# A change to a kernel

A Trainium2 kernel in raw Bass. Each change is traced through the code before it is run; then its result is given, and at the end why.

## The inputs

From the reference program:

~~~python
kernel_name = 'mk_cond_seq_d2_seqx_r4_622d43'
~~~

The reference program's inputs, by name, type and shape:

~~~text
x: float32 [8, 256, 512]
itok_B_17_1546: int32 [8]
itok_B_1_2: int32 [8]
_lenS: int32 [8]
L0_cond_Wq: float32 [512, 512]
L0_cond_Wk: float32 [512, 512]
L0_cond_Wv: float32 [512, 512]
L0_cond_Wp: float32 [512, 512]
L0_cond_bp: float32 [512]
L0_cond_cW1: float32 [512, 2048]
L0_cond_cb1: float32 [2048]
L0_cond_cW2: float32 [2048, 512]
L0_cond_cb2: float32 [512]
L0_cond_mW1: float32 [1024, 2048]
L0_cond_mb1: float32 [2048]
L0_cond_mW2: float32 [2048, 512]
L0_cond_mb2: float32 [512]
L1_cond_W_down: float32 [3, 512, 256]
L1_cond_b_down: float32 [3, 256]
L1_cond_W_up: float32 [3, 256, 512]
L1_cond_b_up: float32 [3, 512]
L1_cond_ln_w: float32 [3, 512]
L1_cond_ln_b: float32 [3, 512]
~~~

## The kernel

This version passes the check below. Parts that the changes do not touch are left out, as marked.

~~~python
from contextlib import ExitStack
import concourse.bass as bass
from concourse import mybir
F32 = mybir.dt.float32
F32R = mybir.dt.float32r
I32 = mybir.dt.int32
ACT = mybir.ActivationFunctionType
ALU = mybir.AluOpType
AX_X = mybir.AxisListType.X
P = 128
LN_EPS = 1e-5
KB = 1024
def build(nc, x, codes, experts, Wq, Wk, Wv, Wp, bp, cW1, cb1, cW2, cb2, mW1, mb1, mW2, mb2,
          W_down, b_down, W_up, b_up, ln_w, ln_b, out):
    B, T, V = x.shape
    H = cW1.shape[1]
    E, _, BN = W_down.shape
    SEQ = 2
    TB = SEQ * T
    NB = B // SEQ
    NBAT = NB // 2
    KT = V // P
    TT = TB // P
    TS = T // P
    MT = BN // P
    SCALE = float(V) ** -0.5
    NQ = H // (2 * P)
    QB = 3 * NQ
    RB = 2 * NQ
    EW = KT * BN
    x_rows = x.rearrange("b t v -> (b t) v")
    out_rows = out.rearrange("b t v -> (b t) v")
    cw1 = cW1.rearrange("(k p) n -> p k n", p=P)
    mw1 = mW1.rearrange("(k p) n -> p k n", p=P)
    cw2 = cW2.rearrange("(c p) n -> p c n", p=P)
    mw2 = mW2.rearrange("(c p) n -> p c n", p=P)
    square = [w.rearrange("(k p) n -> p k n", p=P) for w in (Wq, Wk, Wv, Wp)]
    down_v = W_down.rearrange("e (k p) n -> p (e k) n", p=P)
    up_v = W_up.rearrange("e (k p) n -> p (e k) n", p=P)
    bdown_v = b_down.rearrange("e (m p) -> (e m) p", p=P)
    row_of = lambda a: a.rearrange("(o b) -> o b", o=1)
    ln_v = (b_up, ln_w, ln_b)
    proj_hi = nc.dram_tensor("proj_hi", (P, 2, KT * V), F32, kind="Internal").ap()
    proj_lo = nc.dram_tensor("proj_lo", (P, 2, KT * V), F32, kind="Internal").ap()
    pre_d = nc.dram_tensor("pre_d", (NQ, P, 4 * TB), F32, kind="Internal").ap()
    xt_d = nc.dram_tensor("xt_d", (2, P, KT * TB), F32, kind="Internal").ap()
    BIAS = ((bp, V), (cb1, H), (cb2, V), (mb1, H), (mb2, V))
    offs, at_row = [], 0
    for _, n in BIAS:
        offs.append(at_row)
        at_row += n // P
    NROW = at_row
    BP, CB1, CB2, MB1, MB2 = offs
    with ExitStack() as ctx:
        sb = lambda name, shape, dt=F32: ctx.enter_context(nc.sbuf_tensor(name, shape, dt))
        sem = lambda name: ctx.enter_context(nc.semaphore(name))
        arena = sb("arena", [P, 220 * 256])
        base = nc.sbuf_base - 220 * KB
        at = lambda name, off, shape, dt=F32: nc.alloc_sbuf_tensor_at(name, shape, dt, offset=base + off)
        X0, Y0, W1H, S0, W1R, W2R, SB0, ACC0, R0 = (k * KB for k in (0, 56, 112, 140, 144, 152, 160, 184, 200))
        ident = sb("ident", [P, P])
# ... lines 62 to 94 left out
        w2_raw = at("w2_raw", W2R, [P, 2, 2, V])
        sbc = at("sbc", SB0, [P, 3, 4, TB])
        acc = at("acc", ACC0, [P, KT, 2 * TB])
        xf = at("xf", R0, [P, 2, KT, TB])
# ... lines 99 to 135 left out
        def ln_row(pp, s, i):
            if pp == 0:
                return ln_a[:, s, i, :]
            r = 3 * s + i
            return ln_b1[:, r, :] if r < 4 else ln_b2[:, r - 4, :]
        def z_tile(pp, t):
            if pp:
                return acc[:, t, 0:TB]
            return z_a[:, t, :] if t < 3 else z_b[:, 0, :]
        ps = [ctx.enter_context(nc.psum_tensor(f"bank{i}", [P, 512], F32)) for i in range(8)]
        wq_in, wk_in, wv_in = ([sem(f"w{w}_in{t}") for t in range(KT)] for w in "qkv")
# ... lines 147 to 152 left out
        e_in = [sem(f"e_in{s}") for s in range(2)]
        pre_in = [sem(f"pre_in{s}") for s in range(3)]
        pre_out = [sem(f"pre_out{s}") for s in range(3)]
        ln_in = [sem(f"ln_in{s}") for s in range(2)]
        stored = [sem(f"stored{s}") for s in range(2)]
# ... lines 158 to 164 left out
        wtr_lo, wp_l, fold_lo, x_l, y_l, v_l, pT_l, w1_l1, w1_l2, w2_l, e_l, xp_l, h3_l, t_lo = (
            sem(n) for n in ("wtr_lo", "wp_l", "fold_lo", "x_l", "y_l", "v_l", "pT_l", "w1_l1", "w1_l2", "w2_l",
                             "e_l", "xp_l", "h3_l", "t_lo"))
        s1_done, s2_done, s5_done, c11_done, c12_done, c22_done, c21_done = (sem(n) for n in (
            "s1_done", "s2_done", "s5_done", "c11_done", "c12_done", "c22_done", "c21_done"))
        g_done = {k: sem(f"g{k}_done") for k in ("11", "12", "22", "21")}
        hid_h = {k: sem(f"hid_h{k}") for k in ("11", "12", "22", "21")}
        hid_l = {k: sem(f"hid_l{k}") for k in ("11", "12", "22", "21")}
        s_step, t_step, evac, resid_done, clip_done = (sem(n) for n in (
            "s_step", "t_step", "evac", "resid_done", "clip_done"))
        consts, iotas, ident_ready, bias_ready, ids_step, ids_ready, cb_step = (sem(n) for n in (
            "consts", "iotas", "ident_ready", "bias_ready", "ids_step", "ids_ready", "cb_step"))
        max_done, nmax_done, rinv_done, probs_done = (sem(n) for n in (
            "max_done", "nmax_done", "rinv_done", "probs_done"))
        z_sum, st_done, ag_done, ve_done, rstd_done, z_cent, z_done = (sem(n) for n in (
            "z_sum", "st_done", "ag_done", "ve_done", "rstd_done", "z_cent", "z_done"))
        phase_of = lambda i: i // NQ
        quad = lambda b, i: QB * b + i
        has_l2 = lambda i: 0 <= i < QB and phase_of(i) != 1
        l2_of = lambda b, i: RB * b + (i if i < NQ else i - NQ)
        T_ORDER = ("B11", "B21", "T1", "T2", "T3", "B22", "T4")
        T_NO = {n: k for k, n in enumerate(T_ORDER)}
        W_NO = {n: k for k, n in enumerate(("A11", "A12", "S1", "S2", "A22", "S3", "S4"))}
        TILE = {"11": (0, 0, 0), "12": (0, 1, 1), "22": (1, 1, 2), "21": (1, 0, 3)}
        def mm3(dst, w_h, w_l, a_h, a_l, start, stop, **kw):
            nc.tensor.matmul(dst, w_l, a_h, start=start, stop=False, **kw)
            nc.tensor.matmul(dst, w_h, a_h, start=False, stop=False, **kw)
            return nc.tensor.matmul(dst, w_h, a_l, start=False, stop=stop, **kw)
        def pe_prologue(pe):
            pe.wait_ge(ident_ready, 1)
            for i, (src, landed, bank0) in enumerate(((wq_raw, wq_in, 0), (wk_raw, wk_in, 4), (wv_raw, wv_in, 0))):
                if i == 2:
                    pe.wait_ge(wtr_lo, KT)
                for t in range(KT):
                    pe.wait_ge(landed[t], 16)
                    for k in range(KT):
                        last = nc.tensor.transpose(ps[bank0 + k][:, t * P:(t + 1) * P],
                                                   src[:, t, k * P:(k + 1) * P], ident[:, :])
                        if t == KT - 1:
                            last.then_inc(wtr_mm, 1)
            for m in range(KT):
                for k in range(KT):
                    if m == 0:
                        pe.wait_ge(wtr_lo, KT + k + 1)
                    last = mm3(ps[4 + m][:, :], wt_hi[0][:, k, m * P:(m + 1) * P], wt_lo[0][:, k, m * P:(m + 1) * P],
                               wt_hi[1][:, k, :], wt_lo[1][:, k, :], k == 0, k == KT - 1)
                last.then_inc(fold_mm, 1)
            pe.wait_ge(wtr_lo, 3 * KT)
            pe.wait_ge(wp_l, 1)
            for m in range(KT):
                for k in range(KT):
                    last = mm3(ps[m][:, :], wt_hi[2][:, k, m * P:(m + 1) * P], wt_lo[2][:, k, m * P:(m + 1) * P],
                               wp_hi[:, k, :], wp_lo[:, k, :], k == 0, k == KT - 1)
                last.then_inc(fold_mm, 1)
            pe.wait_ge(fold_lo, 1)
            pe.wait_ge(bias_in, 16 * len(BIAS))
            nc.tensor.transpose(ps[4][:, 0:NROW], bias_rows[0:NROW, :], ident[0:NROW, 0:NROW])
            pe.wait_ge(bd_in, 16 * B)
            for b in range(B):
                last = nc.tensor.transpose(ps[4][:, 64 + MT * b:64 + MT * (b + 1)],
                                           bd_rows[0:MT, b * P:(b + 1) * P], ident[0:MT, 0:MT])
            last.then_inc(bias_mm, 1)
        def pe_tr(pe, n, bank0):
            pe.wait_ge(x_in, 16 * (n + 1))
            for k in range(KT):
                if n % 2:
                    pe.wait_ge(y_l, 4 * (n - 1) + k + 1)
                elif n:
                    pe.wait_ge(c21_done, QB * (n // 2))
                else:
                    pe.wait_ge(fold_lo, KT + k + 1)
                for t in range(TT):
# ... lines 237 to 239 left out
        def pe_y(pe, n):
            b, i = divmod(n, 2)
            if i == 0:
                if b:
                    pe.wait_ge(aw_in[0], 32)
                    pe.wait_ge(evac, 8 * RB * b)
                    pe.wait_ge(c11_done, QB * b)
                    pe.wait_ge(c12_done, QB * b)
                else:
                    pe.wait_ge(fold_lo, KT)
                    pe.wait_ge(bias_ready, 2)
# ... lines 251 to 260 left out
        def pe_scores(pe, n):
            i = n % 2
            pe.wait_ge(y_l, 4 * n + 4)
            for t in range(TT):
                if i == 0:
                    pe.wait_ge(x_l, 4 * (n + 1) + t + 1)
                else:
                    pe.wait_ge(exp_done, 4 * (n - 1) + t + 1)
                seq = slice(t // TS * T, (t // TS + 1) * T)
# ... lines 270 to 289 left out
        def pe_probs_T(pe, n):
            i = n % 2
            for b in range(SEQ):
                pe.wait_ge(exp_done, 4 * (n + 1 - i) + 2 * i + b + 1)
                pe.wait_ge(probs_done, TT * n + (b + 1) * TS)
                for u in range(TS):
                    for s in range(TS):
                        last = nc.tensor.transpose(ps[2 * i + b][:, u * T + s * P:u * T + (s + 1) * P],
                                                   probs[:, i, b * TS + s, u * P:(u + 1) * P], ident[:, :])
                last.then_inc(pT_mm, 1)
# ... lines 300 to 348 left out
                def residual(t):
                    if pp and t >= 2:
                        pe.wait_ge(h3_l, 2 * n + 2)
                    for k in range(KT):
                        nc.tensor.matmul(ps[4 * pp + t][:, k * P:(k + 1) * P],
                                         acc[:, k, pp * TB + t * P:pp * TB + (t + 1) * P], ident[:, :],
                                         start=k == 0, stop=True, skip_group_check=True)
                def product(t):
                    s, tok = t // TS, slice(t * P, (t + 1) * P)
                    for m in range(MT):
                        w = slice(EW + m * V, EW + (m + 1) * V)
                        last = mm3(ps[4 * pp + t][:, :], h3_hi[:, m, tok], h3_lo[:, m, tok], e_hi[:, s, w],
                                   e_lo[:, s, w], False, True, skip_group_check=True)
                    last.then_inc(up_mm, 1)
# ... lines 363 to 377 left out
        def pe_mlp(pe, b):
            def l1(i, bank, w, t, start):
                hi, lo = (tc_hi, tc_lo) if phase_of(i) == 2 else (ta_hi, ta_lo)
                which = phase_of(i) // 2
                if i in (0, 1, 2 * NQ, 2 * NQ + 1):
                    pe.wait_ge(t_lo, 14 * b + 7 * which + T_NO[t] + 1)
                for k in range(2):
                    last = mm3(ps[3 * (i % 2) + bank][:, :], w1_hi[:, i % 2, W_NO[w], k, :],
                               w1_lo[:, i % 2, W_NO[w], k, :], hi[:, T_NO[t], k, :], lo[:, T_NO[t], k, :],
                               start and k == 0, k == 1, skip_group_check=True)
                return last
            def first(i, which):
                g = quad(b, i)
                if which == 1:
                    pe.wait_ge(w1_l1, 3 * g + 2)
                    if i >= 2:
                        pe.wait_ge(c21_done, g - 1)
                    elif b == 0:
                        pe.wait_ge(ao_done, 8)
                    else:
                        pe.wait_ge(z_sum, 4 * (i + 1))
                    l1(i, 0, "A11", "B11", True).then_inc(p1_mm, 1)
                elif which == 2:
                    if i >= 2:
                        pe.wait_ge(c11_done, g - 1)
                    l1(i, 1, "A12", "B21", True).then_inc(p2_mm, 1)
                elif which == 5:
                    pe.wait_ge(w1_l1, 3 * g + 3)
                    if i >= 2:
                        pe.wait_ge(c12_done, g - 1)
                    l1(i, 2, "S1", "T1", True).then_inc(p5_mm, 1)
                else:
                    pe.wait_ge(s1_done, g + 1)
                    l1(i, 0, "S2", "T2", False).then_inc(p6_mm, 1)
            def second(i, which):
                g = quad(b, i)
                if which == 7:
                    pe.wait_ge(w1_l2, 2 * g + 2)
                    pe.wait_ge(s2_done, g + 1)
                    l1(i, 0, "S3", "T3", False).then_inc(p7_mm, 1)
                elif which == 4:
                    pe.wait_ge(c22_done, g + 1)
                    l1(i, 0, "A22", "T4", False).then_inc(p4_mm, 1)
                else:
                    pe.wait_ge(s5_done, g + 1)
                    l1(i, 2, "S4", "B22", False).then_inc(p3_mm, 1)
            def l2(i, k):
                r = l2_of(b, i)
                reg, slot = phase_of(i) // 2, r % 2
                t, j = divmod(k, KT)
                if k == 0:
                    pe.wait_ge(w2_l, r + 1)
                    pe.wait_ge(hid_l["11"], r + 1)
                    pe.wait_ge(hid_l["21"], r + 1)
                elif k == KT:
                    pe.wait_ge(hid_l["12"], r + 1)
                    pe.wait_ge(hid_l["22"], r + 1)
                if 8 * (r - RB * b) + k >= 2:
                    pe.wait_ge(evac, 8 * r + k - 1)
                elif b:
                    pe.wait_ge(z_sum, 8)
                else:
                    pe.wait_ge(ao_done, 8)
                for c in range(2):
                    w = slice(j * P, (j + 1) * P)
                    last = mm3(ps[6 + k % 2][:, :], w2_hi[reg][:, slot, c, w], w2_lo[reg][:, slot, c, w],
                               hid_hi[reg][:, slot, c, t, :], hid_lo[reg][:, slot, c, t, :], c == 0, c == 1)
                last.then_inc(l2_mm, 1)
            for it in range(QB + 2):
                new, old, dn = it < QB, 0 <= it - 1 < QB, has_l2(it - 2)
                if it == QB + 1 and b + 1 < NBAT:
                    pe_tr(pe, 2 * b + 2, 0)
                for step, which in enumerate((1, 2, 7, 5, 6, 4, 3)):
                    if which in (1, 2, 5, 6):
                        if new:
                            first(it, which)
                    elif old:
                        second(it - 1, which)
                    if dn:
                        l2(it - 2, step)
                if dn:
                    l2(it - 2, 7)
        def pe_program(pe):
            pe_prologue(pe)
            for b in range(NBAT):
                pe_attention(pe, b)
                if b:
                    pe_expert(pe, b - 1)
                pe_mlp(pe, b)
            pe_expert(pe, NBAT - 1)
        def act_copy(dst, src):
            return nc.scalar.activation(dst, src, ACT.Copy)
        def raw_blocks(i):
            raw = w1_raw[:, i % 2, :, :]
            return raw[:, 0:2, 0:P], raw[:, 2:4, 0:P], raw[:, 0:2, P:2 * P], raw[:, 2:4, P:2 * P]
        def act_w1_first(act, b, i, part):
            g = quad(b, i)
            a11, a12, _, _ = raw_blocks(i)
            if part == 0:
                act.wait_ge(w1_in[i % 2], 16 * (g // 2) + 16)
                if i >= 2:
                    act.wait_ge(p6_mm, g - 1)
                elif i == 0:
                    act.wait_ge(pv_mm, 8 * b + 8)
                elif b:
                    act.wait_ge(stored[0], 64 * b)
                    act.wait_ge(h3_l, 4 * b)
                act_copy(w1_hi[:, i % 2, 0, :, :], a11).then_inc(w1_h1, 1)
                act_copy(w1_hi[:, i % 2, 1, :, :], a12).then_inc(w1_h1, 1)
            else:
                act.wait_ge(s_step, 4 * g + 3)
                act_copy(w1_hi[:, i % 2, 2:4, :, :], s_f[:, 0:2, :, :]).then_inc(w1_h1, 1)
        def act_w1_second(act, b, i):
            g = quad(b, i)
            if i >= 2:
                act.wait_ge(p3_mm, g - 1)
            act_copy(w1_hi[:, i % 2, 4, :, :], raw_blocks(i)[3]).then_inc(w1_h2, 1)
            act.wait_ge(s_step, 4 * g + 4)
            act_copy(w1_hi[:, i % 2, 5:7, :, :], s_f[:, 2:4, :, :]).then_inc(w1_h2, 1)
        def act_w2(act, b, i):
            r = l2_of(b, i)
            act.wait_ge(w2_in[r % 2], 16 * (r // 2) + 16)
            if r % RB >= 2:
                act.wait_ge(l2_mm, 8 * (r - 1))
            if i >= NQ:
                act.wait_ge(p3_mm, quad(b, 2 * NQ))
            act_copy(w2_hi[phase_of(i) // 2][:, r % 2, :, :], w2_raw[:, r % 2, :, :]).then_inc(w2_h, 1)
        def act_slot_free(act, b, i, key):
            j = i - 3
            if j < 0:
                act.wait_ge(t_lo, 14 * b + 7)
                if i == 2 and b:
                    act.wait_ge(z_done, 8 * b)
            elif phase_of(j) == 1:
                act.wait_ge(pre_out[j % 3], 16 * pre_count(b, j))
            else:
                act.wait_ge(hid_l[key], l2_of(b, j) + 1)
        def act_s(act, b, i, which):
            g = quad(b, i)
            landed, bank, tile, key, done = {1: (p1_mm, 0, 0, "11", s1_done), 2: (p6_mm, 0, 1, "12", s2_done),
                                             5: (p5_mm, 2, 2, "22", s5_done)}[which]
            act_slot_free(act, b, i, key)
            act.wait_ge(landed, g + 1)
            act_copy(sbc[:, i % 3, tile, :], ps[3 * (i % 2) + bank][:, :]).then_inc(done, 1)
        def act_c21_copy(act, b, i):
            act_slot_free(act, b, i, "21")
            act.wait_ge(p4_mm, quad(b, i) + 1)
            act_copy(sbc[:, i % 3, 3, :], ps[3 * (i % 2)][:, :]).then_inc(c21_done, 1)
        def act_gelu(act, b, i, key):
            g, r = quad(b, i), l2_of(b, i)
            c, t, tile = TILE[key]
            col = (MB1 if phase_of(i) else CB1) + 2 * (i % NQ) + c
            kw = dict(bias=bias[:, col:col + 1])
            dst = sbc[:, i % 3, tile, :]
            if key == "21" and phase_of(i) == 0:
                act_slot_free(act, b, i, key)
                act.wait_ge(p4_mm, g + 1)
                last = nc.scalar.activation(dst, ps[3 * (i % 2)][:, :], ACT.Gelu, **kw)
                last.then_inc(c21_done, 1)
                act.wait_ge(c21_done, g + 1)
                return
            act.wait_ge({"11": c11_done, "12": c12_done, "22": c22_done, "21": c21_done}[key], g + 1)
            nc.scalar.activation(dst, dst, ACT.Gelu, **kw).then_inc(g_done[key], 1)
        def act_hid(act, b, i, key):
            r = l2_of(b, i)
            c, t, tile = TILE[key]
            reg = phase_of(i) // 2
            if key != "21" or reg:
                act.wait_ge(g_done[key], gelu_count(b, i, key))
            if r % NQ >= 2:
                act.wait_ge(l2_mm, 8 * (r - 2) + 4 + 4 * t)
            elif reg:
                act.wait_ge(p3_mm, quad(b, 2 * NQ))
            elif r == 0:
                act.wait_ge(proj_out, 64)
            act_copy(hid_hi[reg][:, r % 2, c, t, :], sbc[:, i % 3, tile, :]).then_inc(hid_h[key], 1)
        gelu_count = lambda b, i, key: l2_of(b, i) + 1 if key != "21" else NQ * b + (i - 2 * NQ) + 1
        pre_count = lambda b, i: sum(1 for q in range(NQ, 2 * NQ) if q % 3 == i % 3) * b + sum(
            1 for q in range(NQ, i + 1) if q % 3 == i % 3)
        def t_source(which, name):
            if which == 0:
                return ao[:, int(name[2]) - 1, 2 * (int(name[1]) - 1):2 * int(name[1]), :]
            tok = int(name[2]) - 1
            return acc[:, 2 * (int(name[1]) - 1):2 * int(name[1]), tok * TB:(tok + 1) * TB]
        T_SLOT = {"T1": 0, "T2": 1, "T3": 0, "T4": 0}
        T_STEP = {"T1": 1, "T2": 2, "T3": 3, "T4": 4}
        def t_value(which, name):
            return t_source(which, name) if name[0] == "B" else t_f[:, T_SLOT[name], :, :]
        def act_t(act, b, which, name):
            hi = tc_hi if which else ta_hi
            if name[0] == "T":
                act.wait_ge(t_step, 8 * b + 4 * which + T_STEP[name])
            elif which:
                act.wait_ge(evac, 8 * (RB * b + NQ))
            else:
                act.wait_ge(ao_done, 8 * b + 4 * int(name[2]))
            act_copy(hi[:, T_NO[name], :, :], t_value(which, name)).then_inc(t_hi, 1)
        def act_x(act, n):
            for k in range(KT):
                act.wait_ge(tr_mm, 4 * n + k + 1)
                if n % 2 == 0 and n and k == 0:
                    act.wait_ge(l2_mm, 8 * (RB * (n // 2) - 1))
                    act.wait_ge(resid_done, n)
                act_copy(xf[:, n % 2, k, :], ps[k][:, :])
                act_copy(x_hi[:, n % 2, k, :], ps[k][:, :]).then_inc(x_h, 1)
        def act_tiles(act, landed, n0, bank0, dst, done):
            for k in range(4):
                act.wait_ge(landed, n0 + k + 1)
                act_copy(dst(k), ps[bank0 + k][:, :]).then_inc(done, 1)
        def act_exps(act, n):
            i = n % 2
            for t in range(TT):
                act.wait_ge(nmax_done, TT * n + t + 1)
                nc.scalar.activation(probs[:, i, t, :], ps[t][:, 0:T], ACT.Exp, bias=nmx[:, t:t + 1], scale=SCALE,
                                     accum_out=rsum[:, t:t + 1]).then_inc(exp_done, 1)
        def act_probs_T(act, n):
            i = n % 2
            for b in range(SEQ):
                act.wait_ge(pT_mm, 2 * n + b + 1)
                act_copy(pT_hi[i][:, b, :], ps[2 * i + b][:, :]).then_inc(pT_h, 1)
        def act_ao(act, n, bank0):
            for e in range(KT):
                act.wait_ge(pv_mm, 4 * n + e + 1)
                nc.scalar.activation(ao[:, n % 2, e, :], ps[bank0 + e][:, :], ACT.Identity,
                                     bias=bias[:, BP + e:BP + e + 1]).then_inc(ao_done, 1)
        def act_expert_piece(act, bb, k):
            n = 8 * bb + k
            pp, part, s = k // 4, k // 2 % 2, k % 2
            act.wait_ge(e_in[k % 2], 16 * (n // 2) + 16)
            if pp:
                act.wait_ge((down_mm, up_mm)[part], (2, 4)[part] * (2 * bb + 1))
            elif bb + 1 < NBAT:
                act.wait_ge(v_mm, 8 * (bb + 2))
            else:
                act.wait_ge(p3_mm, QB * NBAT)
            act_copy(e_hi[:, s, part * EW:(part + 1) * EW], e_raw[:, k % 2, :]).then_inc(e_h, 1)
        def act_xp(act, n):
            bb, pp = divmod(n, 2)
            for j in range(KT):
                act.wait_ge(clip_done, 4 * n + j + 1)
                if j == 0:
                    if pp:
                        act.wait_ge(down_mm, 2 * n)
                    elif bb + 1 < NBAT:
                        act.wait_ge(s_mm, 8 * (bb + 2))
                act_copy(xp_hi[:, j, :], acc[:, j, pp * TB:(pp + 1) * TB]).then_inc(xp_h, 1)
# ... lines 624 to 637 left out
        def act_mlp(act, b, tail):
            cms_t = {10: ("B11", "B21"), 11: ("T1",), 12: ("T2", "T3"), 13: ("B22",), 14: ("T4",)}
            for it in range(QB + 2):
                new, old = it < QB, 0 <= it - 1 < QB
                ph, pph = phase_of(it), phase_of(it - 1)
# ... lines 643 to 674 left out
        def act_prologue(act):
            act.dma_start(exp_i[:, :], row_of(experts)).then_inc(experts_in, 16)
            act_tiles(act, wtr_mm, 0, 0, lambda k: wt_hi[0][:, k, :], wtr_hi)
            for (src, n), off in zip(BIAS, offs):
                act.dma_start(bias_rows[off:off + n // P, :], src.rearrange("(r p) -> r p", p=P)).then_inc(bias_in, 16)
            act_tiles(act, wtr_mm, KT, 4, lambda k: wt_hi[1][:, k, :], wtr_hi)
            act_tiles(act, wtr_mm, 2 * KT, 0, lambda k: wt_hi[2][:, k, :], wtr_hi)
            act.wait_ge(wp_in, 16)
            act_copy(wp_hi[:, :, :], wp_raw[:, :, :]).then_inc(wp_h, 1)
            for slot, bank0 in ((0, 4), (1, 0)):
                act_tiles(act, fold_mm, slot * KT, bank0,
                          lambda k: aw_hi[slot][:, k * V:(k + 1) * V], fold_hi)
# ... lines 687 to 728 left out
        def act_expert_last(act):
            bb = NBAT - 1
            for k in range(4):
                act_expert_piece(act, bb, k)
            act_xp(act, 2 * bb)
            act_down(act, 2 * bb)
            act_expert_piece(act, bb, 4)
            act_expert_piece(act, bb, 5)
            act_xp(act, 2 * bb + 1)
            act_expert_piece(act, bb, 6)
            act_expert_piece(act, bb, 7)
            act_down(act, 2 * bb + 1)
        def act_program(act):
            act_prologue(act)
            for b in range(NBAT):
                act_attention(act, b)
                act_mlp(act, b, b + 1 < NBAT)
            act_expert_last(act)
        sub = lambda dst, a, hi: nc.vector.tensor_tensor(dst, a, hi.bitcast(F32), ALU.subtract)
        def dve_tiles(dve, hi_sem, n0, bank0, hi, lo, lo_sem):
            for k in range(4):
                dve.wait_ge(hi_sem, n0 + k + 1)
                sub(lo(k), ps[bank0 + k][:, :], hi(k)).then_inc(lo_sem, 1)
        def dve_s(dve, b, i):
            g = quad(b, i)
            a11, a12, a21, a22 = raw_blocks(i)
            if i == 0:
# ... lines 756 to 765 left out
            nc.vector.tensor_tensor(s_f[:, 3, :, :], a12, s_f[:, 1, :, :], ALU.subtract).then_inc(s_step, 1)
        def dve_w1_first(dve, b, i):
            g = quad(b, i)
            a11, a12, _, _ = raw_blocks(i)
            dve.wait_ge(w1_h1, 3 * g + 1)
            sub(w1_lo[:, i % 2, 0, :, :], a11, w1_hi[:, i % 2, 0, :, :]).then_inc(w1_l1, 1)
            dve.wait_ge(w1_h1, 3 * g + 2)
            sub(w1_lo[:, i % 2, 1, :, :], a12, w1_hi[:, i % 2, 1, :, :]).then_inc(w1_l1, 1)
            dve.wait_ge(w1_h1, 3 * g + 3)
            sub(w1_lo[:, i % 2, 2:4, :, :], s_f[:, 0:2, :, :], w1_hi[:, i % 2, 2:4, :, :]).then_inc(w1_l1, 1)
        def dve_w1_second(dve, b, i):
            g = quad(b, i)
            dve.wait_ge(w1_h2, 2 * g + 1)
            sub(w1_lo[:, i % 2, 4, :, :], raw_blocks(i)[3], w1_hi[:, i % 2, 4, :, :]).then_inc(w1_l2, 1)
            dve.wait_ge(w1_h2, 2 * g + 2)
            sub(w1_lo[:, i % 2, 5:7, :, :], s_f[:, 2:4, :, :], w1_hi[:, i % 2, 5:7, :, :]).then_inc(w1_l2, 1)
        def dve_w2(dve, b, i):
            r = l2_of(b, i)
            reg = phase_of(i) // 2
            dve.wait_ge(w2_h, r + 1)
            sub(w2_lo[reg][:, r % 2, :, :], w2_raw[:, r % 2, :, :], w2_hi[reg][:, r % 2, :, :]).then_inc(w2_l, 1)
        def dve_s_pre(dve, b, i, which):
            g = quad(b, i)
            landed, bank, tile, done = {1: (p1_mm, 0, 0, s1_done), 2: (p6_mm, 0, 1, s2_done),
                                        5: (p5_mm, 2, 2, s5_done)}[which]
            dve.wait_ge(pre_in[i % 3], 16 * in_count(b, i))
            dve.wait_ge(landed, g + 1)
            dst = sbc[:, i % 3, tile, :]
            nc.vector.tensor_tensor(dst, ps[3 * (i % 2) + bank][:, :], dst, ALU.add).then_inc(done, 1)
        in_count = lambda b, i: sum(1 for q in range(2 * NQ, QB) if q % 3 == i % 3) * b + sum(
            1 for q in range(2 * NQ, i + 1) if q % 3 == i % 3)
        def dve_c21_pre(dve, b, i):
            dve.wait_ge(p4_mm, quad(b, i) + 1)
            dst = sbc[:, i % 3, 3, :]
            nc.vector.tensor_tensor(dst, ps[3 * (i % 2)][:, :], dst, ALU.add).then_inc(c21_done, 1)
        def dve_c(dve, b, i, key):
            g = quad(b, i)
            first, landed, bank, tile, done = {"11": (s1_done, p2_mm, 1, 0, c11_done),
                                               "22": (s5_done, p7_mm, 0, 2, c22_done),
                                               "12": (s2_done, p3_mm, 2, 1, c12_done)}[key]
            dve.wait_ge(first, g + 1)
            dve.wait_ge(landed, g + 1)
            dst = sbc[:, i % 3, tile, :]
            nc.vector.tensor_tensor(dst, ps[3 * (i % 2) + bank][:, :], dst, ALU.add).then_inc(done, 1)
        def dve_hid(dve, b, i, key):
            r = l2_of(b, i)
            c, t, tile = TILE[key]
            reg = phase_of(i) // 2
            dve.wait_ge(hid_h[key], r + 1)
            sub(hid_lo[reg][:, r % 2, c, t, :], sbc[:, i % 3, tile, :], hid_hi[reg][:, r % 2, c, t, :])\
                .then_inc(hid_l[key], 1)
        def dve_evac(dve, b, i, k):
            r = l2_of(b, i)
            t, j = divmod(k, KT)
            bank = ps[6 + k % 2]
# ... lines 821 to 829 left out
            dve.wait_ge(evac, 8 * r + k - 7)
            if r % RB == NQ and k == 0:
                dve.wait_ge(resid_done, 2 * b + 2)
            if r % RB == RB - 1:
                nc.vector.scalar_tensor_tensor(out=dst, in0=bank[:, :], scalar=bias[:, MB2 + j:MB2 + j + 1], in1=dst,
                                               op0=ALU.add, op1=ALU.add).then_inc(evac, 1)
            else:
                nc.vector.tensor_tensor(dst, bank[:, :], dst, ALU.add).then_inc(evac, 1)
        def dve_t_sum(dve, b, which, name):
            a, c = {"T1": ("B12", "B11"), "T2": ("B22", "T1"), "T3": ("B22", "B12"), "T4": ("B21", "T2")}[name]
            n0 = 14 * b + 7 * which
            step = 8 * b + 4 * which
            if name == "T1":
                if which:
                    dve.wait_ge(evac, 8 * (RB * b + NQ))
                    dve.wait_ge(w2_l, RB * b + NQ)
                else:
                    dve.wait_ge(ao_done, 8 * b + 8)
                    dve.wait_ge(tr_mm, 8 * b + 8)
            elif name == "T2":
                dve.wait_ge(t_step, step + 1)
            elif name == "T3":
                dve.wait_ge(t_lo, n0 + T_NO["T1"] + 1)
                dve.wait_ge(t_step, step + 2)
            else:
                dve.wait_ge(t_lo, n0 + T_NO["T3"] + 1)
            nc.vector.tensor_tensor(t_f[:, T_SLOT[name], :, :], t_value(which, a), t_value(which, c), ALU.subtract)\
                .then_inc(t_step, 1)
        def dve_t(dve, b, which, name):
            hi, lo = (tc_hi, tc_lo) if which else (ta_hi, ta_lo)
            k = T_NO[name]
            dve.wait_ge(t_hi, 14 * b + 7 * which + k + 1)
            sub(lo[:, k, :, :], t_value(which, name), hi[:, k, :, :]).then_inc(t_lo, 1)
        def dve_resid(dve, b):
            dve.wait_ge(t_hi, 14 * b + 14)
            dve.wait_ge(t_lo, 14 * b + 14)
            if b:
                dve.wait_ge(xr_in, 32 * b)
            else:
                dve.wait_ge(x_h, 8)
            for t in range(2):
                dst = acc[:, :, t * TB:(t + 1) * TB]
                nc.vector.tensor_tensor(dst, dst, xf[:, t, :, :], ALU.add).then_inc(resid_done, 1)
        def dve_clip(dve, n):
            b, t = divmod(n, 2)
            for j in range(KT):
                dve.wait_ge(evac, 8 * (RB * b + RB - 1) + KT * t + j + 1)
                dst = acc[:, j, t * TB:(t + 1) * TB]
                nc.vector.tensor_scalar(dst, dst, 0.0, 1.0, ALU.max, ALU.min).then_inc(clip_done, 1)
        def dve_x_lo(dve, n):
            for k in range(KT):
                dve.wait_ge(x_h, 4 * n + k + 1)
                sub(x_lo[:, n % 2, k, :], ps[k][:, :], x_hi[:, n % 2, k, :]).then_inc(x_l, 1)
        def dve_softmax(dve, n):
            i = n % 2
            def shift(t):
                dve.wait_ge(max_done, TT * n + t + 1)
                nc.vector.tensor_scalar_mul(nmx[:, t:t + 1], mx[:, t:t + 1], -SCALE).then_inc(nmax_done, 1)
# ... lines 888 to 901 left out
        def dve_probs_T(dve, n):
            i = n % 2
            for b in range(SEQ):
                dve.wait_ge(pT_h, 2 * n + b + 1)
                sub(pT_lo[i][:, b, :], ps[2 * i + b][:, :], pT_hi[i][:, b, :]).then_inc(pT_l, 1)
        def dve_expert_piece(dve, bb, k):
            part, s = k // 2 % 2, k % 2
            dve.wait_ge(e_h, 8 * bb + k + 1)
            w = slice(part * EW, (part + 1) * EW)
            sub(e_lo[:, s, w], e_raw[:, k % 2, :], e_hi[:, s, w]).then_inc(e_l, 1)
        def dve_xp(dve, n):
            pp = n % 2
            for j in range(KT):
                dve.wait_ge(xp_h, 4 * n + j + 1)
                sub(xp_lo[:, j, :], acc[:, j, pp * TB:(pp + 1) * TB], xp_hi[:, j, :]).then_inc(xp_l, 1)
        def dve_h3(dve, n):
            for m in range(MT):
                dve.wait_ge(h3_h, 2 * n + m + 1)
                sub(h3_lo[:, m, :], gel[:, m, :], h3_hi[:, m, :]).then_inc(h3_l, 1)
        def dve_z(dve, n):
            bb, pp = divmod(n, 2)
            for t in range(TT):
                dve.wait_ge(up_mm, 4 * n + t + 1)
                if t == 0:
                    dve.wait_ge(ln_in[pp], 96 * (bb + 1))
                nc.vector.tensor_tensor(z_tile(pp, t), ps[4 * pp + t][:, :], ln_row(pp, t // TS, 0), ALU.add)\
                    .then_inc(z_sum, 1)
# ... lines 929 to 972 left out
        def dve_columns(dve):
            dve.wait_ge(codes_in, 16)
            dve.wait_ge(iotas, 2)
            nc.vector.tensor_copy(codes_f[:, :], codes_i[:, :]).then_inc(cb_step, 1)
            nc.vector.tensor_copy(feat_f[:, :], feat_i[:, :]).then_inc(cb_step, 1)
            dve.wait_ge(cb_step, 2)
            dve.wait_ge(bias_ready, 2)
            for k in range(KT):
                nc.vector.tensor_scalar(cb_all[:, :, k, :], codes_f[:, :].rearrange("p (n s) -> p n s", s=SEQ),
                                        feat_f[:, k:k + 1], bias[:, CB2 + k:CB2 + k + 1], ALU.is_equal, ALU.add)\
                    .then_inc(cb_step, 1)
            dve.wait_ge(cb_step, 2 + KT)
        def dve_attention(dve, b):
            n = 2 * b
            if b == 0:
                dve_x_lo(dve, n)
            dve_tiles(dve, y_h, 4 * n, 4, lambda k: y_hi[0][:, k, :], lambda k: y_lo[0][:, k, :], y_l)
            dve_x_lo(dve, n + 1)
            if b == 0:
                dve_columns(dve)
            dve_tiles(dve, y_h, 4 * n + 4, 4, lambda k: y_hi[1][:, k, :], lambda k: y_lo[1][:, k, :], y_l)
            dve_softmax(dve, n)
            dve_tiles(dve, v_h, 4 * n, 4, lambda k: vv_hi[:, 0, k, :], lambda k: vv_lo[:, 0, k, :], v_l)
            dve_softmax(dve, n + 1)
            dve_tiles(dve, v_h, 4 * n + 4, 4, lambda k: vv_hi[:, 1, k, :], lambda k: vv_lo[:, 1, k, :], v_l)
            dve_probs_T(dve, n)
            dve_probs_T(dve, n + 1)
# ... lines 1000 to 1019 left out
            if b:
# ... lines 1021 to 1023 left out
                dve_s(dve, b, 0)
            dve_w1_first(dve, b, 0)
            dve_t(dve, b, 0, "T3")
            dve_t_sum(dve, b, 0, "T4")
# ... lines 1028 to 1035 left out
        def dve_mlp(dve, b):
            for it in range(QB + 2):
                new, old, dn = it < QB, 0 <= it - 1 < QB, has_l2(it - 2)
                ph, pph = phase_of(it), phase_of(it - 1)
                def down(k):
                    if dn:
                        dve_evac(dve, b, it - 2, k)
                if has_l2(it - 3):
                    dve_evac(dve, b, it - 3, 7)
                if dn:
                    dve_hid(dve, b, it - 2, "12")
                if new and ph == 2:
                    dve_s_pre(dve, b, it, 1)
                if new:
                    dve_w1_second(dve, b, it)
                if it + 1 < QB:
                    dve_s(dve, b, it + 1)
                down(0)
                if new:
                    dve_c(dve, b, it, "11")
                if it + 1 < QB:
                    dve_w1_first(dve, b, it + 1)
                down(1)
                if old:
                    dve_c(dve, b, it - 1, "22")
                if old and pph != 1 and it - 1 not in (-1,):
                    dve_hid(dve, b, it - 1, "11")
                if it == QB + 1 and b + 1 < NBAT:
                    dve_x_lo(dve, 2 * b + 2)
                down(2)
                if new and ph == 2:
                    dve_s_pre(dve, b, it, 5)
                if old and pph != 1:
                    dve_hid(dve, b, it - 1, "22")
                down(3)
                if old and pph != 1:
                    dve_w2(dve, b, it - 1)
                if new and ph == 2:
                    dve_s_pre(dve, b, it, 2)
                if it == QB + 1:
                    dve_clip(dve, 2 * b)
                down(4)
                if old and pph == 2:
                    dve_c21_pre(dve, b, it - 1)
                down(5)
                if it == 10:
                    dve_t(dve, b, 1, "B11")
                    dve_t(dve, b, 1, "B21")
                    dve_t_sum(dve, b, 1, "T1")
                elif it == 11:
                    dve_t_sum(dve, b, 1, "T2")
                    dve_t(dve, b, 1, "T1")
                elif it == 12:
                    dve_t_sum(dve, b, 1, "T3")
                    dve_t(dve, b, 1, "T2")
                elif it == 13:
                    dve_t(dve, b, 1, "T3")
                    dve_t_sum(dve, b, 1, "T4")
                    dve_t(dve, b, 1, "B22")
                elif it == 14:
                    dve_t(dve, b, 1, "T4")
                elif it == 15:
                    dve_resid(dve, b)
                if old:
                    dve_c(dve, b, it - 1, "12")
                if old and pph != 1:
                    dve_hid(dve, b, it - 1, "21")
                down(6)
            dve_evac(dve, b, QB - 1, 7)
            dve_clip(dve, 2 * b + 1)
        def dve_expert_last(dve):
            bb = NBAT - 1
            for k in range(4):
                dve_expert_piece(dve, bb, k)
            dve_xp(dve, 2 * bb)
            dve_h3(dve, 2 * bb)
            dve_expert_piece(dve, bb, 4)
            dve_expert_piece(dve, bb, 5)
            dve_xp(dve, 2 * bb + 1)
            dve_z(dve, 2 * bb)
            dve_expert_piece(dve, bb, 6)
# ... lines 1117 to 1121 left out
        def dve_program(dve):
            dve_prologue(dve)
            for b in range(NBAT):
                dve_attention(dve, b)
                dve_mlp(dve, b)
            dve_expert_last(dve)
        def pool_program(pool):
            nc.gpsimd.memset(ident[:, :], 0.0).then_inc(iotas, 1)
            nc.gpsimd.iota(feat_i[:, :], pattern=[[P, KT]], base=0, channel_multiplier=1).then_inc(iotas, 1)
            pool.wait_ge(iotas, 2)
            nc.gpsimd.affine_select(out=ident[:, :], in_=ident[:, :], compare_op=ALU.not_equal, fill=1.0, base=0,
                                    pattern=[[-1, P]], channel_multiplier=1).then_inc(ident_ready, 1)
            pool.wait_ge(consts, 1)
            for n in range(NB):
                pool.wait_ge(ve_done, n + 1)
                if n:
                    pool.wait_ge(z_done, 4 * n)
                nc.gpsimd.tensor_tensor(rstd[:, :], veps[:, :], mhalf[:, :], ALU.pow).then_inc(rstd_done, 1)
        def expert_id(sp, seq):
            return sp.value_load(exp_id[0:1, seq:seq + 1], min_val=0, max_val=E - 1)
        def load_w1(sp, b, i):
            g = quad(b, i)
            src = (cw1[:, 0:KT, :], mw1[:, 0:KT, :], mw1[:, KT:2 * KT, :])[phase_of(i)]
            c = (i % NQ) * 2 * P
            sp.dma_start(w1_raw[:, i % 2, :, :], src[:, :, c:c + 2 * P]).then_inc(w1_in[i % 2], 16)
        def load_w2(sp, b, i):
            r = l2_of(b, i)
            src = mw2 if phase_of(i) else cw2
            c = 2 * (i % NQ)
            sp.dma_start(w2_raw[:, r % 2, :, :], src[:, c:c + 2, :]).then_inc(w2_in[r % 2], 16)
        def load_x(sp, n):
            sp.dma_start(x_raw[:, :, :], x_rows[n * TB:(n + 1) * TB, :].rearrange("(t p) v -> p t v", p=P))\
                .then_inc(x_in, 16)
        def load_piece(sp, bb, k):
            pp, part, s = k // 4, k // 2 % 2, k % 2
            e = expert_id(sp, 4 * bb + 2 * pp + s)
            if part:
                sp.dma_start(e_raw[:, k % 2, :].rearrange("p (k n) -> p k n", k=MT),
                             up_v[:, bass.ds(e * MT, MT), :]).then_inc(e_in[k % 2], 16)
            else:
                sp.dma_start(e_raw[:, k % 2, :].rearrange("p (k n) -> p k n", k=KT),
                             down_v[:, bass.ds(e * KT, KT), :]).then_inc(e_in[k % 2], 16)
        def load_norm(sp, bb, pp):
            for s in range(SEQ):
                e = expert_id(sp, 4 * bb + 2 * pp + s)
                for i, src in enumerate(ln_v):
                    sp.dma_start(ln_row(pp, s, i), src[bass.ds(e, 1), :].to_broadcast([P, V])).then_inc(ln_in[pp], 16)
        def store_pair(sp, n):
            bb, pp = divmod(n, 2)
            for t in range(TT):
                sp.wait_ge(z_done, 4 * n + t + 1)
                sp.dma_start(out_rows[n * TB + t * P:n * TB + (t + 1) * P, :], z_tile(pp, t)).then_inc(stored[pp], 16)
        def sync_mlp(sp, b):
            for it in range(QB + 2):
                if it + 2 < QB:
                    sp.wait_ge(w1_l2, 2 * quad(b, it) + 2)
                    load_w1(sp, b, it + 2)
                if has_l2(it):
                    r = l2_of(b, it)
                    if it in (0, 1, 2 * NQ, 2 * NQ + 1):
                        sp.wait_ge(t_lo, 14 * b + 7 * (it // NQ // 2) + 7)
                    if r >= 2:
                        sp.wait_ge(w2_l, r - 1)
                    load_w2(sp, b, it)
                if b and it == 1:
                    store_pair(sp, 2 * b - 1)
                if b and it == 4:
                    sp.wait_ge(z_done, 8 * b)
                    for t in range(2):
                        sp.dma_start(xf[:, t, :, :].rearrange("p k n -> p (k n)"), xt_d[t, :, :]).then_inc(xr_in, 16)
                j = it - 1
                if 0 <= j and phase_of(j) == 1:
                    g = quad(b, j)
                    sp.wait_ge(c12_done, g + 1)
                    sp.wait_ge(c21_done, g + 1)
                    sp.dma_start(pre_d[j - NQ, :, :], sbc[:, j % 3, :, :].rearrange("p c n -> p (c n)"))\
                        .then_inc(pre_out[j % 3], 16)
                j = it + 1
                if 2 * NQ <= j < QB:
                    if phase_of(j - 3) == 1:
                        sp.wait_ge(pre_out[j % 3], 16 * pre_count(b, j - 3))
                    else:
                        for key in ("11", "12", "22", "21"):
                            sp.wait_ge(hid_l[key], l2_of(b, j - 3) + 1)
                    sp.wait_ge(pre_out[(j - NQ) % 3], 16 * pre_count(b, j - NQ))
                    sp.dma_start(sbc[:, j % 3, :, :].rearrange("p c n -> p (c n)"), pre_d[j - 2 * NQ, :, :])\
                        .then_inc(pre_in[j % 3], 16)
        def sync_program(sp):
            for dst, src, landed in zip((wq_raw, wk_raw, wv_raw), square, (wq_in, wk_in, wv_in)):
                for t in range(KT):
                    sp.dma_start(dst[:, t, :], src[:, t, :]).then_inc(landed[t], 16)
            sp.dma_start(codes_i[:, :], row_of(codes).to_broadcast([P, B])).then_inc(codes_in, 16)
            sp.dma_start(wp_raw[:, :, :], square[3]).then_inc(wp_in, 16)
            sp.wait_ge(ids_ready, 1)
            for b in range(B):
                e = expert_id(sp, b)
                sp.dma_start(bd_rows[0:MT, b * P:(b + 1) * P], bdown_v[bass.ds(e * MT, MT), :]).then_inc(bd_in, 16)
            sp.wait_ge(wtr_mm, 2 * KT)
            load_x(sp, 0)
            load_w1(sp, 0, 0)
            load_w1(sp, 0, 1)
# ... lines 1223 to 1228 left out
            for b in range(1, NBAT):
                sp.wait_ge(w2_l, RB * b)
                load_x(sp, 2 * b)
                sp.wait_ge(w1_l2, 2 * QB * b)
                load_piece(sp, b - 1, 0)
                load_piece(sp, b - 1, 1)
                sp.wait_ge(p3_mm, QB * b)
                sp.wait_ge(proj_out, 64)
                for slot in range(2):
# ... lines 1238 to 1262 left out
            bb = NBAT - 1
            sp.wait_ge(w1_l2, 2 * QB * NBAT)
            load_piece(sp, bb, 0)
            load_piece(sp, bb, 1)
            sp.wait_ge(resid_done, 2 * NBAT)
            load_norm(sp, bb, 0)
            for k in (2, 3):
                sp.wait_ge(e_l, 8 * bb + k - 1)
                load_piece(sp, bb, k)
            for key in ("11", "12", "22", "21"):
                sp.wait_ge(hid_l[key], RB * NBAT)
            load_norm(sp, bb, 1)
            for k in (4, 5, 6, 7):
# ... lines 1276 to 1283 left out
        def _(sp):
            sync_program(sp)
        @block.gpsimd
        def _(pool):
            pool_program(pool)
        @block.scalar
        def _(act):
            act_program(act)
        @block.vector
        def _(dve):
            dve_program(dve)
        @block.tensor
        def _(pe):
            pe_program(pe)
_INS = ['x', 'itok_B_17_1546', 'itok_B_1_2', 'L0_cond_Wq', 'L0_cond_Wk', 'L0_cond_Wv', 'L0_cond_Wp', 'L0_cond_bp',
# ... lines 1299 to 1301 left out
def kernel(**inputs):
# ... lines 1303 to 1307 left out
    for name in _INS:
        a = np.ascontiguousarray(inputs[name])
        arrays[f"in_{name}"] = a
        args.append(nc.dram_tensor(f"in_{name}", a.shape, mybir.dt.from_np(a.dtype), kind="ExternalInput").ap())
    shape = inputs['x'].shape
    args.append(nc.dram_tensor("out_0", shape, F32, kind="ExternalOutput").ap())
# ... lines 1314 to 1317 left out
~~~

## The check

Each version is built for the chip and then run in the instruction-level simulator with its race detector on. The run must end, and the outputs must be finite and agree with the reference within bounds. A version can fail by a data race, a semaphore race, a deadlock, NaN or inf, wrong values, a read of memory that it has not written, or a refusal by the build. The simulator fills memory that was never written with NaN and refuses most reads of bytes that still belong to an earlier tile.

## Change 1, to the kernel above

~~~diff
--- before.py
+++ after.py
@@ -453,10 +453,9 @@
                             first(it, which)
                     elif old:
                         second(it - 1, which)
-                    if dn:
-                        l2(it - 2, step)
-                if dn:
-                    l2(it - 2, 7)
+                    if dn and step in (1, 3):
+                        for k in range(4):
+                            l2(it - 2, 2 * (step - 1) + k)
         def pe_program(pe):
             pe_prologue(pe)
             for b in range(NBAT):
~~~

### Trace

1. One hunk, in `pe_mlp`. Previously `l2(it - 2, step)` followed each of the seven steps and `l2(it - 2, 7)` closed the trip. Now k = 0..3 are issued after step 1 and k = 4..7 after step 3. Touched: PSUM banks 6 and 7 (`ps[6 + k % 2]`), `l2_mm`, and waits on `w2_l`, `hid_l`, `evac`. Shapes, operands and increments stay the same.

2. Index check. step 1 gives 2*(1-1)+k = 0..3, and step 3 gives 2*(3-1)+k = 4..7. All eight products occur once and in order, so `l2_mm` still gains 8 per r. Counts such as `8 * (r - 1)` in `act_w2` keep their meaning.

3. New PE order within a trip: first 1, first 2, l2 0..3, second 7, first 5, l2 4..7, first 6, second 4, second 3. The step sequence comes from `enumerate((1, 2, 7, 5, 6, 4, 3))`, so which = 6 is step 4 and which = 4 is step 5.

4. Do banks 6 and 7 get overwritten too early? `l2` waits `pe.wait_ge(evac, 8 * r + k - 1)`. For k = 2 that is 8r+1, the evacuation of k = 0 from bank 6. For k = 7 it is 8r+6, the evacuation of k = 5 from bank 7. The bank reuse is closed by that line.

5. Are operands ready? k = 0 still waits `w2_l`, `hid_l["11"]`, `hid_l["21"]`; k = 4 (== KT) waits `hid_l["12"]` and `hid_l["22"]`. The vector queue issues `dve_hid(dve, b, it - 2, "12")` at the head of the trip and "22" a trip earlier. These reads are guarded.

6. Can the first group progress? k = 3 needs evac 8r+2, that is `down(1)`. Ahead of it in `dve_mlp` stand `dve_c(.., "11")`, needing `p2_mm` (already issued at step 1), and `dve_w1_first(it + 1)`, needing `w1_h1` from the scalar queue. The order in `act_mlp` is left out, so this part stays open; nothing printed blocks it.

7. Can the second group progress? k = 4 needs 8r+3 (`down(2)`), behind `dve_c(it-1, "22")`, whose `p7_mm` comes from step 2, already issued. k = 5 needs 8r+4 (`down(3)`), behind `dve_s_pre(it, 5)`, whose `p5_mm` comes from step 3, ahead of the group. k = 6 needs 8r+5, so evacuations k = 0..4 including `down(4)`.

8. What precedes `down(4)` on the vector queue? `if new and ph == 2: dve_s_pre(dve, b, it, 2)`. Its table gives `2: (p6_mm, 0, 1, s2_done)` and it runs `dve.wait_ge(landed, g + 1)`. The increment of `p6_mm` to g+1 is in `l1(i, 0, "S2", "T2", False).then_inc(p6_mm, 1)`, at step 4, behind l2 k = 6 and 7 on the tensor queue. The Trainium skill (PSUM) states that vector queues are strict FIFO, and TensorE matmuls start in program order, so neither side can pass its wait.

9. Does a trip meet both conditions? Needed: it in phase 2 with it-2 also in phase 2. The trip `it == 10` waiting `evac` for NQ rounds agrees with NQ = 8, QB = 24. it = 16, 17 have it-2 = 14, 15 in phase 1, so no l2. At it = 18, b = 0: it-2 = 16, r = 8. k = 6 waits evac >= 69; evacuations of k = 0..3 bring it to 68. The vector engine then waits at `p6_mm` >= 19, while first(18, 6) sits behind k = 6. Both stop.

10. Could the old order have had this? There k = 6 came after step 6, with first 6 and second 4 already issued, so `p6_mm` was 19 and the wait was met. Could evac be raised elsewhere? Part of `dve_evac` is left out, but its printed wait `8 * r + k - 7` shows one increment per k in order, so no surplus reaches 69.

11. A second cycle of the same kind: k = 7 needs `down(5)`, behind `dve_c21_pre(it - 1)`, which waits `p4_mm` from step 5. It is hidden behind the first.

12. Earlier trips: at it = 2 (phase 0), `down(4)` and `down(5)` have no `p6_mm` or `p4_mm` wait of their own. They sit behind `dve_w2`, which needs `w2_h` from the unseen scalar order. A stall could already occur there, again of the same kind.

13. Weighing: no new unguarded access was found, since every product keeps its waits. The cycle at it = 18 between the tensor queue (evac 69) and the vector queue (p6_mm 19) holds on every schedule. The forecast is a deadlock.

Verdict before the run: it deadlocks (chance of passing: 2 in 100).

### Result

The version deadlocked.

~~~text
DeadlockException: Deadlock detected!
simulate(): machine quiescent with 43 timeline(s) still parked — deadlock:
  core 0 I-1027: parked on SemWait { wait: SyncWait { sync_type: semaphore, id: 226, ant_name: Some("ve_done"), wait_mode: sem_ge_imm, wait_value: Some(1), wait_reg: None }, receive_overhead_ns: 35 }
  core 0 I-1800: parked on SemWait { wait: SyncWait { sync_type: semaphore, id: 194, ant_name: Some("c21_done"), wait_mode: sem_ge_imm, wait_value: Some(18), wait_reg: None }, receive_overhead_ns: 8 }
  core 0 I-374: parked on SemWait { wait: SyncWait { sync_type: semaphore, id: 182, ant_name: Some("w1_l2"), wait_mode: sem_ge_imm, wait_value: Some(40), wait_reg: None }, receive_overhead_ns: 0 }
  core 0 I-4147: parked on SemWait { wait: SyncWait { sync_type: semaphore, id: 156, ant_name: Some("p6_mm"), wait_mode: sem_ge_imm, wait_value: Some(19), wait_reg: None }, receive_overhead_ns: 7 }
  core 0 I-8521: parked on SemWait { wait: SyncWait { sync_type: semaphore, id: 209, ant_name: Some("evac"), wait_mode: sem_ge_imm, wait_value: Some(69), wait_reg: None }, receive_overhead_ns: 29 }
[cut]
~~~

## Trying a fix

Steps 8 and 9 found it: `I-8521` waits for `evac` 69 (r = 8, k = 6), `I-4147` for `p6_mm` 19. Step 11 gives the second cycle, k = 7 behind `p4_mm`. The second group must follow step 5, past both increments; moving it only past step 4 would leave step 11's cycle.

~~~diff
--- before.py
+++ after.py
@@ -454,7 +454,7 @@
                     elif old:
                         second(it - 1, which)
-                    if dn and step in (1, 3):
+                    if dn and step in (1, 5):
                         for k in range(4):
-                            l2(it - 2, 2 * (step - 1) + k)
+                            l2(it - 2, step - 1 + k)
         def pe_program(pe):
             pe_prologue(pe)
~~~

`step - 1 + k` gives 0..3 and 4..7, so counts hold. `down(4)` and `down(5)` now wait on first 6 and second 4, both queued before k = 4. Those need `s1_done` and `c22_done`, raised on the vector queue before `down(2)` or by the scalar queue. The first group evidently passed at it = 18. The left-out scalar order in later trips remains a risk, a small one, since the operand and bank waits are unchanged. Chance of passing: 90 in 100.

The patched version passed the check.

The run confirms that the batched order finishes without a cycle; the patched version was not run on a chip. The patch cures the fault and still issues two groups of four. It gives up the second group's place after step 3, and k = 4 and 5 wait for step 5 only because the group stays whole. That the left-out scalar order is harmless in later trips was a guess; the run bears it out. No other printed place needs the same mend.

## Why change 1 failed

A wait on the tensor queue must not stand ahead of a matmul on which the vector queue depends before it can satisfy that wait. The rule follows from the code's waits and from the Trainium skill (PSUM), which states that the vector queue is strict FIFO and that matmuls start in program order. Before the change, k = 6 and 7 came after steps 4 and 5. A chip would hang on the same two waits (not run).

The trace in hindsight. The forecast was right, and steps 8 and 9 decided it. Step 6 left the scalar order open, step 10 rested partly on omitted lines of `dve_evac`, and step 12 left an earlier stall possible. The first run settles these: the tensor queue reached k = 6 of r = 8 and `evac` never came to 69, so no earlier trip stalled. Step 11's second cycle follows from the code but no run showed it alone; the patched version lacks it, because k = 7 comes after step 5. The parked `c21_done` wait for 18 is likely a consumer of the `dve_c21_pre` that step 11 names.

To carry over. When products that share two banks are bunched earlier on the tensor queue, find for each one the evacuation it waits for, and check that nothing ahead of that evacuation on the vector queue needs, directly or through another queue, a matmul now placed behind the product. Run this in every phase, and above all where the vector queue gains extra waits, here the third one.
